# A change to a kernel

A Trainium2 kernel in Tile. Each change is traced through the code before it is run; then its result is given, and at the end why.

## The inputs

From the reference program:

~~~python
kernel_name = 'mk_decoder_postln_d1_seqx_r4_4fc5f6'
~~~

The reference program's inputs, by name, type and shape:

~~~text
x: float32 [2, 512, 1024]
ctx_4096: float32 [2, 1024, 1024]
L0_attn_wq: float32 [4096, 1024]
L0_attn_wk: float32 [1024, 1024]
L0_attn_wv: float32 [1024, 1024]
L0_attn_wo: float32 [1024, 4096]
L0_xattn_x1_scale: float32 [1]
L0_xattn_x1_zp: float32 [1]
L0_xattn_x2_scale: float32 [1]
L0_xattn_x2_zp: float32 [1]
L0_ffn_w_gate: float32 [2752, 1024]
L0_ffn_w_up: float32 [2752, 1024]
L0_ffn_w_down: float32 [1024, 2752]
~~~

## The kernel

This version passes the check below. Parts that the changes do not touch are left out, as marked.

~~~python
from contextlib import ExitStack
import concourse.bass as bass
import concourse.tile as tile
from concourse import mybir
from concourse.bass import ts
from concourse.masks import make_identity
from concourse._compat import with_exitstack
F32 = mybir.dt.float32
BF16 = mybir.dt.bfloat16
I32 = mybir.dt.int32
F32R = mybir.dt.float32r
AF = mybir.ActivationFunctionType
ALU = mybir.AluOpType
AX = mybir.AxisListType
PSUM = bass.MemoryType.PSUM
P = 128
B = 2
N = 512
NT = B * N
D = 1024
KC = D // P
NTT = NT // P
TPB = N // P
NQ = 32
NKV = 8
G = NQ // NKV
M = 1024
INTER = 2752
NCHUNK = INTER // P
REST = INTER - NCHUNK * P
HALF = 512
KH = KC // 2
NH = N // 2
Q4 = D // 4
LN_EPS = 1e-5
QSCALE = P ** -0.5
RND = 8388608.0
QMID = 128.0
MASKED = -3.0e38
def inverse_root(nc, pool, ve):
    sd = pool.tile([P, 1], F32, tag="ln_sd", name="ln_sd")
    nc.scalar.activation(sd, ve, AF.Sqrt)
    r0 = pool.tile([P, 1], F32, tag="ln_r0", name="ln_r0")
    nc.vector.reciprocal(r0, sd)
    c = pool.tile([P, 1], F32, tag="ln_c", name="ln_c")
    nc.vector.scalar_tensor_tensor(c, r0, r0, ve, ALU.mult, ALU.mult)
    nc.vector.tensor_scalar(c, c, -0.5, 1.5, ALU.mult, ALU.add)
    r = pool.tile([P, 1], F32, tag="ln_r", name="ln_r")
    nc.vector.tensor_tensor(r, r0, c, ALU.mult)
    return r
def layer_norm(nc, pool, x):
    stats = pool.tile([P, 2, 6], F32, tag="ln_stats", name="ln_stats")
    for h in range(2):
        nc.vector.bn_stats(stats[:, h, :], x[:, ts(h, HALF)])
    mv = pool.tile([P, 2], F32, tag="ln_mv", name="ln_mv")
    nc.vector.bn_aggr(mv, stats)
    ve = pool.tile([P, 1], F32, tag="ln_ve", name="ln_ve")
    nc.vector.tensor_scalar(ve, mv[:, 1:2], LN_EPS, None, ALU.add)
    r = inverse_root(nc, pool, ve)
# ... lines 60 to 72 stand in the diff
    s1, s2, s4 = (s[:, k] for k in range(3))
    nc.vector.tensor_tensor(s1, a21, a22, ALU.add)
    nc.vector.tensor_tensor(s2, s1, a11, ALU.subtract)
    nc.vector.tensor_tensor(a21, a11, a21, ALU.subtract)
    nc.vector.tensor_tensor(s4, a12, s2, ALU.subtract)
    return a11, a12, s4, a22, s1, s2, a21
def strassen(nc, psum, work, left, right, outs, name):
    c11, c12, c21, c22 = outs
    def product(ps, k, start):
        for c in range(KH):
            nc.tensor.matmul(ps, left[k - 1][:, c, :], right[k - 1][:, c, :],
                             start=start and c == 0, stop=c == KH - 1, skip_group_check=True)
    one, two = (psum.tile([P, NH], F32, tag="p", name=f"prod{h}_{name}") for h in range(2))
    p1, u2, u3 = (work.tile([P, NH], F32, tag=f"st{k}", name=f"st{k}_{name}", bufs=1) for k in range(3))
    product(one, 1, True)
    nc.scalar.copy(p1, one)
    yield
    product(two, 6, True)
    nc.vector.tensor_tensor(u2, two, p1, ALU.add)
    yield
    product(one, 2, False)
    nc.scalar.copy(c11, one)
    yield
    product(two, 7, False)
    nc.vector.tensor_tensor(u3, two, p1, ALU.add)
    yield
    three = psum.tile([P, NH], F32, tag="p", name=f"prod2_{name}")
    product(three, 5, True)
    nc.vector.tensor_tensor(c22, three, u3, ALU.add)
    yield
    product(two, 4, False)
    nc.vector.tensor_tensor(c21, two, p1, ALU.add)
    yield
    product(three, 3, False)
    nc.vector.tensor_tensor(c12, three, u2, ALU.add)
    yield
class Background:
    def __init__(self):
        self.queue = []
    def add(self, steps, share=1):
        self.queue.append([steps, share, 0])
    def step(self):
        while self.queue:
            item = self.queue[0]
            item[2] += 1
            if item[2] % item[1]:
                return
            try:
                next(item[0])
                return
            except StopIteration:
                self.queue.pop(0)
    def drain(self):
        while self.queue:
# ... lines 127 to 133 stand in the diff
        qpool = ctx.enter_context(tc.tile_pool(name="a_q", bufs=8))
        kvpool = ctx.enter_context(tc.tile_pool(name="a_kv", bufs=2))
        work = ctx.enter_context(tc.tile_pool(name="a_work", bufs=2))
        ps_s = ctx.enter_context(tc.tile_pool(name="ps_s", bufs=1, space=PSUM))
        ps_t = ctx.enter_context(tc.tile_pool(name="ps_t", bufs=1, space=PSUM))
        ps_o = ctx.enter_context(tc.tile_pool(name="ps_o", bufs=1, space=PSUM))
        groups = [(b, g) for b in range(B) for g in range(NKV)]
        STEPS = 6
        PAIRS = 1 + G // 2
        order = [(b, g, j) for b, g in groups for j in range(PAIRS)]
        weights, lefts, right = {}, {}, {}
        def load_weight(n):
            if n >= len(order):
                return
            _, g, j = order[n]
            w = wpool.tile([P, 2, KC, P], F32, tag="w", name=f"w_{n}")
            for h in range(2):
                src = (wv_d if h else wk_d)[g] if j == 0 else wq_d[g * G + 2 * (j - 1) + h]
                nc.sync.dma_start(out=w[:, h], in_=src)
            weights[n] = w
        def prepare(n):
            if n < len(order):
                lefts[n] = strassen_left(nc, wpool, weights[n], f"s_{n}")
        def load_x(b):
            xT = xbuf.tile([P, KC, N], F32, tag=f"x{b}", name=f"xT{b}")
            for c in range(KC):
                if b == 0 and c % 2 == 0:
                    for h, src in enumerate((wk_d, wv_d)):
                        nc.sync.dma_start(out=weights[0][:, h, c : c + 2], in_=src[0][:, c : c + 2])
                queue = nc.scalar if b == 0 else nc.sync
                queue.dma_start(out=xT[:, c, :], in_=xT_d[ts(c, P), ts(b, N)])
            return xT
# ... lines 166 to 172 stand in the diff
                for h in range(2):
                    nc.tensor.matmul(ps[h], weights[0][:, h, c], x0[:, c], start=c == 0, stop=c == KC - 1)
            for h in range(2):
                nc.scalar.copy(outs[h], ps[h])
            load_weight(2)
            prepare(1)
            right[0] = strassen_right(nc, tpool, x0, "t_0")
        def project(n):
            b, g, j = order[n]
            if j == 0:
                c1 = kT[b, g] = kvpool.tile([P, N], F32, tag="kT", name=f"kT_{n}")
                c2 = vT[b, g] = kvpool.tile([P, N], F32, tag="vT", name=f"vT_{n}", bufs=1)
            else:
                c1, c2 = (qpool.tile([P, N], F32, tag="qT", name=f"qT_{n}_{h}") for h in range(2))
                qT[b, g, 2 * j - 2], qT[b, g, 2 * j - 1] = c1, c2
            if n == 0:
                project_first((c1, c2))
                yield
                return
            outs = c1[:, :NH], c1[:, NH:], c2[:, :NH], c2[:, NH:]
            for k, _ in enumerate(strassen(nc, ps_p, work, lefts.pop(n), right[b], outs, n)):
                if k == 0:
                    prepare(n + 1)
                elif k == 5:
                    load_weight(n + 2)
                yield
        def transpose_v(b, g):
            ps = ps_t.tile([P, TPB, P], F32, tag="t", name=f"vtr_{b}_{g}")
            for i in range(TPB):
# ... lines 202 to 207 stand in the diff
                yield from project(m * PAIRS + j)
                if j == 0:
                    transpose_v(b, g)
                    yield
        def scores(b, g, i):
            s = work.tile([P, G, P], F32, tag="s", name=f"s_{b}_{g}_{i}")
            ps = ps_s.tile([P, G, 2 * P], F32, tag="s", name=f"ps_{b}_{g}_{i}")
            lo = max(i - 1, 0) * P
            width = (i + 1) * P - lo
            for h in range(G):
                nc.tensor.matmul(
                    ps[:, h, :width], qT[b, g, h][:, ts(i, P)], kT[b, g][:, lo : lo + width],
                    start=True, stop=True,
                )
# ... lines 222 to 228 stand in the diff
            top = work.tile([P, G], F32, tag="top", name=f"top_{b}_{g}_{i}")
            nc.vector.tensor_reduce(top, s, AX.X, ALU.max)
            nc.vector.tensor_scalar(top, top, -QSCALE, None, ALU.mult)
            total = work.tile([P, G], F32, tag="total", name=f"total_{b}_{g}_{i}")
            for h in range(G):
                nc.scalar.activation(
                    s[:, h, :], s[:, h, :], AF.Exp, bias=top[:, h : h + 1], scale=QSCALE,
                    accum_out=total[:, h : h + 1],
                )
            inv = work.tile([P, G], F32, tag="inv", name=f"inv_{b}_{g}_{i}")
            nc.vector.reciprocal(inv, total)
            nc.vector.tensor_tensor(s, s, inv.unsqueeze(2).to_broadcast([P, G, P]), ALU.mult)
            return s
        def transpose_p(b, g, i, s):
            ps = ps_t.tile([P, G, P], F32, tag="t", name=f"pt_{b}_{g}_{i}")
            for h in range(G):
                nc.tensor.transpose(ps[:, h, :], s[:, h, :], ident)
            cur = work.tile([P, G, P], F32, tag="cur", name=f"cur_{b}_{g}_{i}", bufs=1)
# ... lines 247 to 269 stand in the diff
            nc.vector.tensor_tensor(s2, s1, a11, ALU.subtract)
# ... lines 271 to 279 stand in the diff
            if m + 1 == NKV:
                x1 = load_x(1)
                right[1] = strassen_right(nc, tpool, x1, "t_1")
            rest = pieces(m + 1) if m + 1 < len(groups) else iter(())
            for i in range(TPB):
                s = scores(b, g, i)
# ... lines 286 to 296 stand in the diff
                complete.add(b)
def project_out(nc, b, xres, spaces, psum, kept, complete, wo_d, sums, x_d):
    respool, stream, work = spaces
    LAST = NKV // 2 - 1
    steps = [(q, k, s) for q in range(2) for k in (1, 6, 2, 7, 5, 4, 3) for s in range(LAST + 1)]
    steps[:8] = [(0, k, s) for k in (1, 6) for s in range(LAST)] + [(0, k, LAST) for k in (1, 6)]
    loaded = {}
    def load(n):
        if n >= len(steps):
            return
        q, k, s = steps[n]
        left = stream.tile([P, 2, 2, P], F32, tag="left", name=f"ol_{b}_{n}")
        nc.sync.dma_start(out=left, in_=kept[:, k - 1, ts(s, 2), :, ts(q, P)])
        right = stream.tile([P, 2, 2, HALF], F32, tag="right", name=f"or_{b}_{n}")
        src = wo_d[(0, 2, 3)[k - 1]] if k <= 3 else sums[:, k - 4]
        nc.sync.dma_start(out=right, in_=src[:, ts(s, 2)])
        loaded[n] = left, right
    while b and (b - 1, "tokens") not in complete:
        yield
    load(0)
    yield
    x = respool.tile([P, TPB, D], F32, tag="xres", name=f"xres{b}")
    for i in range(TPB):
        nc.sync.dma_start(out=x[:, i], in_=x_d[ts(b * TPB + i, P), :])
        xres[b * TPB + i] = x[:, i]
    for n, (q, k, s) in enumerate(steps):
        while n + 1 < len(steps) and steps[n + 1][2] == LAST and b not in complete:
            yield
        load(n + 1)
        left, right = loaded.pop(n)
        if s == 0:
            if k in (1, 6, 5):
                ps = psum.tile([P, HALF], F32, tag="p", name=f"y_{b}_{n}")
                if k == 1:
                    one = ps
                    p1, u2, u3 = (work.tile([P, HALF], F32, tag=f"y{j}", name=f"y{j}_{b}_{n}") for j in range(3))
                elif k == 6:
                    two = ps
                else:
                    three = ps
        ps = one if k in (1, 2) else three if k in (5, 3) else two
        for c in range(4):
            nc.tensor.matmul(
                ps, left[:, c // 2, c % 2], right[:, c // 2, c % 2],
                start=k in (1, 6, 5) and s == 0 and c == 0, stop=s == LAST and c == 3,
                skip_group_check=True,
            )
        if s == LAST:
            c11, c12, c21, c22 = (x[:, 2 * h + q, ts(e, HALF)] for h in range(2) for e in range(2))
            add = lambda out, in0, in1: nc.vector.tensor_tensor(out, in0, in1, ALU.add)
            if k == 1:
                nc.scalar.copy(p1, one)
# ... lines 349 to 360 left out
            else:
                add(u2, three, u2)
                add(c12, u2, c12)
                complete.add((b, q))
        yield
class Cross:
    def __init__(self, nc, consts, pools, xres, ctx_d, sc_d, spill):
        self.nc, self.pools, self.xres, self.ctx_d, self.spill = nc, pools, xres, ctx_d, spill
        self.ident, self.ident_bf, self.ones_bf = consts
        self.sc_d = sc_d
        self.a2, self.base = {}, {}
    def constants(self):
        nc, sc_d, one = self.nc, self.sc_d, self.pools[0]
# ... lines 374 to 380 left out
        nc.vector.tensor_tensor(self.s12, par[:, 0:1], par[:, 2:3], ALU.mult)
        self.c12 = c12 = one.tile([P, 2], F32, tag="c12", name="c12")
        for k in range(2):
            nc.vector.tensor_scalar(c12[:, k : k + 1], par[:, 2 * k + 1 : 2 * k + 2], -1.0, QMID, ALU.mult, ALU.add)
        self.kcc = one.tile([P, 1], F32, tag="kcc", name="kcc")
        nc.vector.scalar_tensor_tensor(self.kcc, c12[:, 0:1], float(M), c12[:, 1:2], ALU.mult, ALU.mult)
        self.down = one.tile([P, 1], F32, tag="down", name="down")
        nc.vector.memset(self.down, -(RND + QMID))
    def quantise(self, src, k, tmp, out, total=None):
        nc, inv, par = self.nc, self.inv, self.par
        nc.vector.tensor_scalar(tmp, src, inv[:, 2 * k : 2 * k + 1], par[:, 2 * k + 1 : 2 * k + 2], ALU.mult, ALU.add)
        nc.vector.tensor_scalar(tmp, tmp, 0.0, 255.0, ALU.max, ALU.min)
        nc.vector.tensor_scalar(tmp, tmp, RND, None, ALU.add)
        nc.scalar.activation(out, tmp, AF.Identity, bias=self.down, accum_out=total)
    def context(self, b):
        nc = self.nc
        one, raw, work, ps_p = self.pools
# ... lines 398 to 400 left out
        for c in range(KC):
            r = raw.tile([P, D], F32, tag="raw", name=f"raw_{b}_{c}")
            nc.sync.dma_start(out=r, in_=self.ctx_d[b, ts(c, P), :])
            a = one.tile([P, D], BF16, tag=f"a2_{c}", name=f"a2_{b}_{c}")
            self.quantise(r, 1, r, a)
            a2.append(a)
            yield
        base = self.base[b] = one.tile([P, D], F32, tag="base", name=f"base_{b}")
        for e in range(2):
            ps = ps_p.tile([P, HALF], F32, tag="p", name=f"cs_{b}_{e}")
            for c in range(KC):
                nc.tensor.matmul(ps, self.ones_bf, a2[c][:, ts(e, HALF)], start=c == 0, stop=c == KC - 1)
            nc.vector.tensor_scalar(base[:, ts(e, HALF)], ps, self.c12[:, 0:1], self.kcc, ALU.mult, ALU.add)
        yield
    def tokens(self, b, x2T, complete):
        nc, a2, base = self.nc, self.a2[b], self.base[b]
        one, raw, work, ps_p = self.pools
        for i in (0, 2, 1, 3):
            while (b, i % 2) not in complete:
                yield
            t = b * TPB + i
            x = self.xres[t]
            layer_norm(nc, work, x)
            tmp = raw.tile([P, D], F32, tag="raw", name=f"tmp_{t}")
            a1 = work.tile([P, D], BF16, tag="a1", name=f"a1_{t}", bufs=1)
            rows = work.tile([P, 1], F32, tag="rows", name=f"rows_{t}")
            self.quantise(x, 0, tmp, a1, rows)
            nc.vector.tensor_tensor(rows, rows, self.c12[:, 1:2], ALU.mult)
            yield
            a1T = work.tile([P, KC, P], BF16, tag="a1T", name=f"a1T_{t}", bufs=1)
            ps = ps_p.tile([P, KC, P], BF16, tag="p", name=f"q_{t}")
            for c in range(KC):
                nc.tensor.transpose(ps[:, c, :], a1[:, ts(c, P)], self.ident_bf)
            nc.scalar.copy(a1T, ps)
            yield
            for e in range(2):
                half = ts(e, HALF)
                ps = ps_p.tile([P, HALF], F32, tag="p", name=f"m_{t}_{e}")
                for c in range(KC):
                    nc.tensor.matmul(ps, a1T[:, c, :], a2[c][:, half], start=c == 0, stop=c == KC - 1)
                nc.vector.scalar_tensor_tensor(tmp[:, half], ps, rows, base[:, half], ALU.add, ALU.add)
                nc.vector.scalar_tensor_tensor(x[:, half], tmp[:, half], self.s12, x[:, half], ALU.mult, ALU.add)
            layer_norm(nc, work, x)
            yield
            for e in range(2):
                ps = ps_p.tile([P, KC // 2, P], F32, tag="p", name=f"x2_{t}_{e}")
                for c in range(KC // 2):
                    nc.tensor.transpose(ps[:, c, :], x[:, ts(e * (KC // 2) + c, P)], self.ident)
                nc.scalar.copy(x2T[:, ts(e, KC // 2), ts(i, P)], ps)
# ... lines 450 to 458 stand in the diff
        inter = ctx.enter_context(tc.tile_pool(name="c_inter", bufs=5))
        wdp = ctx.enter_context(tc.tile_pool(name="c_wd", bufs=3))
        wbig = ctx.enter_context(tc.tile_pool(name="c_gu", bufs=2))
        ps_gu = ctx.enter_context(tc.tile_pool(name="ps_gu", bufs=4, space=PSUM))
        ps_d = ctx.enter_context(tc.tile_pool(name="ps_d", bufs=2, space=PSUM))
        PER = NCHUNK + 1
        TAIL = 2
# ... lines 466 to 488 stand in the diff
            rows = P if m < NCHUNK else REST
            if rows < P:
                nc.gpsimd.memset(w[rows:], 0.0)
            nc.sync.dma_start(out=w[:rows], in_=wd_d[m * P : m * P + rows, :])
        def split(u):
            hi, lo = (wdp.tile([P, D], F32R, tag=tag, name=f"{tag}_{u}") for tag in ("hi", "lo"))
            nc.scalar.copy(hi, raw[u])
            nc.vector.tensor_tensor(lo, raw[u], hi.bitcast(F32), ALU.subtract)
            halves[u] = (hi, lo)
        def activate(u, g, up, h, g_to=None):
            n = g.shape[-1]
            if u not in acts:
                acts[u] = inter.tile([P, N], F32R, tag="act", name=f"act_{u}")
            act = acts[u] if h is None else acts[u][:, ts(h, NH)]
            a = work.tile([P, N], F32, tag="a", name=f"sg_{u}_{h}")[:, :n]
            nc.scalar.activation(a, g, AF.Sigmoid, scale=1.0 / 128.0)
            if g_to is None:
                g_to = g
            nc.vector.tensor_tensor(g_to, g, a, ALU.mult)
            g = g_to
            nc.vector.scalar_tensor_tensor(g, g, 1.0 / 128.0, up, ALU.mult, ALU.mult)
            nc.vector.tensor_scalar(g, g, -128.0, 127.0, ALU.max, ALU.min)
            a = work.tile([P, N], F32, tag="a", name=f"mag_{u}_{h}")[:, :n]
            r = work.tile([P, N], F32, tag="r", name=f"rnd_{u}_{h}", bufs=1)[:, :n]
            nc.scalar.activation(a, g, AF.Abs)
            nc.scalar.activation(g, g, AF.Sign)
            nc.vector.tensor_scalar(r, a, RND, RND, ALU.add, ALU.subtract)
            nc.vector.tensor_tensor(a, r, a, ALU.is_gt)
            nc.vector.tensor_tensor(r, r, a, ALU.subtract)
            nc.vector.tensor_tensor(act, r, g, ALU.mult)
        def gate_up_tiles(u, h=None):
            n = N if h is None else NH
            return [work.tile([P, N], F32, tag=tag, name=f"{tag}_{u}_{h}")[:, :n] for tag in ("g", "u")]
        def rest_unit(u, b, h=None):
            n, cols = (N, slice(None)) if h is None else (NH, ts(h, NH))
            g, up = gate_up_tiles(u, h)
            nc.gpsimd.memset(g[REST:], 0.0)
            nc.gpsimd.memset(up[REST:], 0.0)
            ps = ps_gu.tile([P, N], F32, tag="p", name=f"rest_{u}_{h}")[:, :n]
            for c in range(KC):
                nc.tensor.matmul(ps, left[u][:, c], x2T[b][:, c, cols], start=c == 0, stop=c == KC - 1)
            nc.scalar.copy(g[:REST], ps[:REST])
            nc.scalar.copy(up[:REST], ps[REST:])
            activate(u, g, up, h)
        def whole_unit(u, b, h):
            pg, pu = (ps_gu.tile([P, NH], F32, tag="p", name=f"whole{k}_{u}_{h}") for k in range(2))
            for ps, w in zip((pg, pu), left[u]):
                for c in range(KC):
# ... lines 537 to 549 stand in the diff
                nc.vector.tensor_copy(acc[t][:, ts(e, HALF)], ps)
# ... lines 551 to 577 stand in the diff
            shift = work.tile([P, 1], F32, tag="shift", name=f"shift_{t}")
# ... lines 579 to 595 stand in the diff
                outs = g[:, :NH], g[:, NH:], up[:, :NH], up[:, NH:]
                for k, _ in enumerate(strassen(nc, ps_gu, work, left.pop(u), right[b], outs, u)):
                    if k == (0 if m == 0 else 3):
                        for args in todo:
                            down(*args)
                        todo = []
                    between(k)
                activate(u, g, up, None)
            split(u)
            if m % 2:
                assert not todo
# ... lines 607 to 626 stand in the diff
    const = ctx.enter_context(tc.tile_pool(name="const", bufs=1))
    resid = ctx.enter_context(tc.tile_pool(name="resid", bufs=1))
    stream = ctx.enter_context(tc.tile_pool(name="stream", bufs=2))
    y_work = ctx.enter_context(tc.tile_pool(name="y_work", bufs=1))
    ident = const.tile([P, P], F32, tag="ident", name="ident")
    make_identity(nc, ident)
    ident_bf = const.tile([P, P], BF16, tag="ident_bf", name="ident_bf")
    nc.vector.tensor_copy(ident_bf, ident)
    ones_bf = const.tile([P, P], BF16, tag="ones_bf", name="ones_bf")
    nc.gpsimd.memset(ones_bf, 1.0)
    ones = const.tile([P, P], F32, tag="ones", name="ones")
    nc.gpsimd.memset(ones, 1.0)
    mask = const.tile([P, P], F32, tag="mask", name="mask")
    nc.gpsimd.affine_select(
        out=mask, in_=ones, compare_op=ALU.is_ge, fill=0.0, base=0, pattern=[[-1, P]], channel_multiplier=1
    )
    mask_i = const.tile([P, P], I32, tag="mask_i", name="mask_i")
    nc.vector.tensor_copy(mask_i, mask)
    keep_cur = const.tile([P, P], F32, tag="keep_cur", name="keep_cur")
# ... lines 646 to 655 stand in the diff
    scratch = ctx.enter_context(tc.tile_pool(name="scratch", bufs=1, space=bass.MemoryType.DRAM))
    pools = (
        ctx.enter_context(tc.tile_pool(name="b_one", bufs=1)),
        ctx.enter_context(tc.tile_pool(name="b_raw", bufs=1)),
        ctx.enter_context(tc.tile_pool(name="b_work", bufs=2)),
        ctx.enter_context(tc.tile_pool(name="ps_p", bufs=2, space=PSUM)),
    )
    spill = {t: scratch.tile([P, D], F32, tag=f"spill{t}", name=f"spill{t}") for t in range(TPB)}
    kept = [scratch.tile([P, 7, NKV, 2, NH], F32, tag=f"kept{b}", name=f"kept{b}") for b in range(B)]
# ... lines 665 to 670 stand in the diff
    def cross_tokens(b):
        x2T[b] = xbuf.tile([P, KC, N], F32, tag=f"x{b}", name=f"x2T{b}")
        yield from cross.tokens(b, x2T[b], complete)
        complete.add((b, "tokens"))
    def sum_output_weights(pool):
        steps = [(g, j, q) for g in range(NKV) for j in range(2) for q in range(2)]
        def load(g, j, q):
            w = pool.tile([P, 4, Q4], F32, tag="w", name=f"wo_{g}_{j}_{q}")
            nc.sync.dma_start(out=w, in_=wo[:, :, g, j, ts(q, Q4)].rearrange("k p e -> p k e"))
            return w
        ahead = load(*steps[0])
        for n, (g, j, q) in enumerate(steps):
            w = ahead
# ... lines 684 to 696 stand in the diff
        def load(m, k):
            w = pool.tile([P, 2, 2, 2, P], F32, tag="w", name=f"raw_{m}_{k}")
            for h in range(2):
                for j in range(2):
                    c = j * KH + k
                    nc.sync.dma_start(out=w[:, h, j], in_=wgu[m, :, h, c : c + 2])
            return w
        ahead = load(*steps[0])
        for n, (m, k) in enumerate(steps):
            w = ahead
            if n + 1 < len(steps):
                ahead = load(*steps[n + 1])
# ... lines 709 to 721 stand in the diff
        if (b, g, i) == (0, 2, 0) and calls[0] % 3 == 1:
            behind.add(cross.context(0), 3)
        if (b, g, i) == (1, 0, 1) and calls[0] % 3 == 1:
            behind.add(output(0, ps_y))
            behind.add(output(1, pools[3]))
            aside.add(cross_tokens(0))
# ... lines 728 to 745 stand in the diff
        elif k != 3:
# ... lines 747 to 753 stand in the diff
    from concourse.bass_utils import run_bass_kernel_spmd
    a = {k: np.asarray(v) for k, v in inputs.items()}
    x = a["x"].reshape(NT, D)
    def heads(w, n):
        return w.reshape(n, P, KC, P).transpose(0, 3, 2, 1)
    gu = np.stack([a["L0_ffn_w_gate"], a["L0_ffn_w_up"]]).reshape(2, INTER, KC, P)
    wgu = gu[:, : NCHUNK * P].reshape(2, NCHUNK, P, KC, P).transpose(1, 4, 0, 3, 2)
    wgu_rest = gu[:, NCHUNK * P :].reshape(2 * REST, KC, P).transpose(2, 1, 0)
    wd = a["L0_ffn_w_down"].T
    arrays = {
        "x": x,
        "xT": x.T,
        "ctx": a["ctx_4096"],
        "wq": heads(a["L0_attn_wq"], NQ),
        "wk": heads(a["L0_attn_wk"], NKV),
        "wv": heads(a["L0_attn_wv"], NKV),
        "wo": a["L0_attn_wo"].T.reshape(NKV, 2, 2, P, 2, HALF).transpose(1, 4, 3, 0, 2, 5).reshape(4, P, NKV, 2, HALF),
        "s1": a["L0_xattn_x1_scale"],
        "z1": a["L0_xattn_x1_zp"],
        "s2": a["L0_xattn_x2_scale"],
        "z2": a["L0_xattn_x2_zp"],
        "wgu": wgu,
        "wgu_rest": wgu_rest,
        "wd": wd,
    }
    arrays = {f"in_{k}_dram": np.ascontiguousarray(v) for k, v in arrays.items()}
    nc = bacc.Bacc("TRN2", target_bir_lowering=False, num_devices=1, dynamic_dma_scratch_size=1024)
    args = [
        nc.dram_tensor(k, v.shape, mybir.dt.from_np(v.dtype), kind="ExternalInput").ap()
        for k, v in arrays.items()
    ]
    args.append(nc.dram_tensor("out_dram", (NT, D), F32, kind="ExternalOutput").ap())
    with tile.TileContext(nc) as tc:
        decoder_layer(tc, *args)
    r = run_bass_kernel_spmd(nc, [arrays], core_ids=[0])
    return r.results[0]["out_dram"].reshape(B, N, D)
~~~

## The check

Each version is built for the chip and then run in the instruction-level simulator with its race detector on. The run must end, and the outputs must be finite and agree with the reference within bounds. A version can fail by a data race, a semaphore race, a deadlock, NaN or inf, wrong values, a read of memory that it has not written, or a refusal by the build. The simulator fills memory that was never written with NaN and refuses most reads of bytes that still belong to an earlier tile. Tile gives a tile its slot at its first write; tiles of one tag take their slots in the order in which the code first writes them, while other ready work may be reordered; a deadlock over slots is found when the kernel is built.

## Change 1, to the kernel above

~~~diff
--- before.py
+++ after.py
@@ -60,13 +60,13 @@
     nc.vector.tensor_scalar(x, x, mv[:, 0:1], r, ALU.subtract, ALU.mult)
 def strassen_right(nc, pool, x, name):
     b11, b12, b21, b22 = (x[:, ts(k, KH), ts(n, NH)] for k in range(2) for n in range(2))
-    t = pool.tile([P, 3, KH, NH], F32, tag="t", name=name)
-    t1, t2, t4 = (t[:, k] for k in range(3))
+    t = pool.tile([P, 4, KH, NH], F32, tag="t", name=name)
+    t1, t2, t3, t4 = (t[:, k] for k in range(4))
     nc.vector.tensor_tensor(t1, b12, b11, ALU.subtract)
     nc.vector.tensor_tensor(t2, b22, t1, ALU.subtract)
-    nc.vector.tensor_tensor(b12, b22, b12, ALU.subtract)
+    nc.vector.tensor_tensor(t3, b22, b12, ALU.subtract)
     nc.vector.tensor_tensor(t4, b21, t2, ALU.subtract)
-    return b11, b21, b22, t4, t1, t2, b12
+    return b11, b21, b22, t4, t1, t2, t3
 def strassen_left(nc, pool, w, name):
     a11, a12, a21, a22 = (w[:, h, ts(k, KH)] for h in range(2) for k in range(2))
     s = pool.tile([P, 3, KH, P], F32, tag="s", name=name)
@@ -127,7 +127,7 @@
             for _ in self.queue.pop(0)[0]:
                 pass
 def attention(nc, tc, consts, xbuf, tpool, ps_p, dram, kept, complete, between):
-    ident, mask_i, keep_cur, keep_prev = consts
+    ident, mask_i, keep_cur = consts
     xT_d, wq_d, wk_d, wv_d = dram
     with ExitStack() as ctx:
         wpool = ctx.enter_context(tc.tile_pool(name="a_w", bufs=2))
@@ -166,7 +166,7 @@
         weights[0] = wpool.tile([P, 2, KC, P], F32, tag="w", name="w_0")
         x0 = load_x(0)
         load_weight(1)
-        qT, kT, vT, v = {}, {}, {}, {}
+        qT, kT, vT, v, vd = {}, {}, {}, {}, {}
         def project_first(outs):
             ps = [ps_p.tile([P, N], F32, tag="p", name=f"first{h}") for h in range(2)]
             for c in range(KC):
@@ -202,6 +202,8 @@
                 nc.tensor.transpose(ps[:, i, :], vT[b, g][:, ts(i, P)], ident)
             v[b, g] = kvpool.tile([P, TPB, P], F32, tag="v", name=f"v_{b}_{g}")
             nc.scalar.copy(v[b, g], ps)
+            vd[b, g] = kvpool.tile([P, TPB - 1, P], F32, tag="vd", name=f"vd_{b}_{g}")
+            nc.vector.tensor_tensor(vd[b, g], v[b, g][:, 1:], v[b, g][:, : TPB - 1], ALU.subtract)
         def pieces(m):
             b, g = groups[m]
             for j in range(PAIRS):
@@ -222,7 +224,7 @@
             if i == 0:
                 nc.gpsimd.memset(s, MASKED)
             else:
-                nc.vector.tensor_copy(s, ps[:, :, 0:P])
+                nc.scalar.copy(s, ps[:, :, 0:P])
             nc.vector.copy_predicated(
                 s, mask_i.unsqueeze(1).to_broadcast([P, G, P]), ps[:, :, width - P : width]
             )
@@ -247,23 +249,24 @@
             if i == 0:
                 nc.vector.tensor_copy(cur, ps)
                 return cur, None
-            prev = work.tile([P, G, P], F32, tag="prev", name=f"prev_{b}_{g}_{i}", bufs=1)
+            both = work.tile([P, G, P], F32, tag="both", name=f"both_{b}_{g}_{i}", bufs=1)
             nc.vector.tensor_tensor(cur, ps, keep_cur.unsqueeze(1).to_broadcast([P, G, P]), ALU.mult)
-            nc.vector.tensor_tensor(prev, ps, keep_prev.unsqueeze(1).to_broadcast([P, G, P]), ALU.mult)
-            return cur, prev
+            nc.scalar.copy(both, ps)
+            return cur, both
         outputs = {}
-        def weigh(b, g, i, cur, prev):
+        def weigh(b, g, i, cur, both):
             ps = ps_o.tile([P, G, P], F32, tag="o", name=f"o_{b}_{g}_{i}")
-            nc.tensor.matmul(ps, v[b, g][:, i, :], cur, start=True, stop=prev is None)
-            if prev is not None:
-                nc.tensor.matmul(ps, v[b, g][:, i - 1, :], prev, start=False, stop=True)
             if i == 0:
-                outputs[b, g] = work.tile([P, 4, 2, NH], F32, tag="oT", name=f"oT_{b}_{g}")
+                nc.tensor.matmul(ps, v[b, g][:, 0, :], cur, start=True, stop=True)
+            else:
+                nc.tensor.matmul(ps, v[b, g][:, i - 1, :], both, start=True, stop=False)
+                nc.tensor.matmul(ps, vd[b, g][:, i - 1, :], cur, start=False, stop=True)
             half, place = divmod(i, 2)
-            nc.scalar.copy(outputs[b, g][:, ts(half, 2), :, ts(place, P)], ps.rearrange("p (k j) t -> p k j t", k=2))
+            if place == 0:
+                outputs[b, g, half] = work.tile([P, 2, 2, NH], F32, tag=f"oT{half}", name=f"oT_{b}_{g}_{half}", bufs=2 - half)
+            nc.scalar.copy(outputs[b, g, half][:, :, :, ts(place, P)], ps.rearrange("p (k j) t -> p k j t", k=2))
         def keep(b, g):
-            o = outputs[b, g]
-            a11, a12, a21, a22 = (o[:, k] for k in range(4))
+            a11, a12, a21, a22 = (outputs[b, g, h][:, k] for h in range(2) for k in range(2))
             t = work.tile([P, 3, 2, NH], F32, tag="oS", name=f"oS_{b}_{g}", bufs=1)
             s4, s1, s2 = (t[:, k] for k in range(3))
             nc.vector.tensor_tensor(s1, a21, a22, ALU.add)
@@ -271,9 +274,11 @@
             nc.vector.tensor_tensor(a21, a11, a21, ALU.subtract)
             nc.vector.tensor_tensor(s4, a12, s2, ALU.subtract)
             to = kept[b]
-            for k, src in ((slice(0, 2), o[:, 0:2]), (slice(3, 4), o[:, 3:4]), (slice(4, 6), t[:, 1:3]),
-                           (slice(6, 7), o[:, 2:3]), (slice(2, 3), t[:, 0:1])):
-                nc.sync.dma_start(out=to[:, k, g], in_=src)
+            nc.sync.dma_start(out=to[:, 0:2, g], in_=outputs[b, g, 0])
+            nc.sync.dma_start(out=to[:, 3, g], in_=a22)
+            nc.sync.dma_start(out=to[:, 4:6, g], in_=t[:, 1:3])
+            nc.sync.dma_start(out=to[:, 6, g], in_=a21)
+            nc.sync.dma_start(out=to[:, 2, g], in_=s4)
         for _ in pieces(0):
             pass
         for m, (b, g) in enumerate(groups):
@@ -286,11 +291,11 @@
                 for _ in range(4):
                     next(rest, None)
                 between(b, g, i)
-                cur, prev = transpose_p(b, g, i, s)
+                cur, both = transpose_p(b, g, i, s)
                 between(b, g, i)
                 for _ in range(STEPS - 4 if i < TPB - 1 else STEPS * TPB):
                     next(rest, None)
-                weigh(b, g, i, cur, prev)
+                weigh(b, g, i, cur, both)
                 between(b, g, i)
             keep(b, g)
             if g == NKV - 1:
@@ -450,9 +455,19 @@
             if t in self.spill:
                 nc.sync.dma_start(out=self.spill[t], in_=x)
             yield
-def feed_forward(nc, tc, xres, spill, x2T, tpool, gate_up, wd_d, pools, out, between):
+def load_factors(nc, w, gate_up, m):
     wgu_d, rest_d, sums = gate_up
-    raw_pool = pools[1]
+    if m == NCHUNK:
+        rest = w.rearrange("p a c i -> p (a c) i")[:, :KC]
+        nc.sync.dma_start(out=rest, in_=rest_d)
+        return rest
+    nc.sync.dma_start(out=w[:, 0:2], in_=wgu_d[m, :, 0].rearrange("p (j c) i -> p j c i", j=2))
+    nc.sync.dma_start(out=w[:, 2], in_=wgu_d[m, :, 1, KH:])
+    nc.sync.dma_start(out=w[:, 3:7], in_=sums[m])
+    return [w[:, k] for k in (0, 1, 5, 2, 3, 4, 6)]
+def feed_forward(nc, tc, ident, xres, spill, x2T, tpool, early, gate_up, wd_d, pools, stream, out, between):
+    wgu_d = gate_up[0]
+    _, raw_pool, b_work, ps_p = pools
     with ExitStack() as ctx:
         accp = ctx.enter_context(tc.tile_pool(name="c_acc", bufs=1))
         work = ctx.enter_context(tc.tile_pool(name="c_work", bufs=2))
@@ -466,23 +481,15 @@
         units = [(b, m) for b in range(B) for m in range(PER)]
         split_at = len(units) - TAIL
         acc, left, raw, halves, acts = {}, {}, {}, {}, {}
-        def load_factors(u):
-            m = units[u][1]
+        def load_unit(u):
             w = wbig.tile([P, 7, KH, P], F32, tag="wbig", name=f"wgu_{u}")
-            if m == NCHUNK:
-                rest = w.rearrange("p a c i -> p (a c) i")[:, :KC]
-                nc.sync.dma_start(out=rest, in_=rest_d)
-                return rest
-            nc.sync.dma_start(out=w[:, 0:2], in_=wgu_d[m, :, 0].rearrange("p (j c) i -> p j c i", j=2))
-            nc.sync.dma_start(out=w[:, 2], in_=wgu_d[m, :, 1, KH:])
-            nc.sync.dma_start(out=w[:, 3:7], in_=sums[m])
-            return [w[:, k] for k in (0, 1, 6, 2, 3, 4, 5)]
+            left[u] = load_factors(nc, w, gate_up, units[u][1])
         def load_tail():
             u = split_at
             w = wbig.tile([P, 2 * KC, P], F32, tag="wbig", name="wtail")
             nc.sync.dma_start(out=w, in_=wgu_d[NCHUNK - 1].rearrange("p h c i -> p (h c) i"))
             left[u] = w[:, :KC], w[:, KC:]
-            left[u + 1] = load_factors(u + 1)
+            load_unit(u + 1)
         def load_down(u):
             m = units[u][1]
             w = raw[u] = wdp.tile([P, D], F32, tag="wd", name=f"wd_{u}", bufs=1)
@@ -537,13 +544,16 @@
                     nc.tensor.matmul(ps, w[:, c], x2T[b][:, c, ts(h, NH)], start=c == 0, stop=c == KC - 1)
             g, _ = gate_up_tiles(u, h)
             activate(u, pg, pu, h, g)
+        def down_parts(ps, us, i, e, start, stop):
+            parts = [(acts[v], half) for v in us for half in halves[v]]
+            for k, (act, half) in enumerate(parts):
+                nc.tensor.matmul(ps, act[:, ts(i, P)], half[:, ts(e, HALF)],
+                                 start=start and k == 0, stop=stop and k == len(parts) - 1)
         def down(us, i, e):
             b, m = units[us[0]]
             t = b * TPB + i
             ps = ps_d.tile([P, HALF], F32, tag="d", name=f"d_{us[0]}_{i}_{e}")
-            parts = [(acts[v], half) for v in us for half in halves[v]]
-            for k, (act, half) in enumerate(parts):
-                nc.tensor.matmul(ps, act[:, ts(i, P)], half[:, ts(e, HALF)], start=k == 0, stop=k == len(parts) - 1)
+            down_parts(ps, us, i, e, True, True)
             if m == 0:
                 if e == 0:
                     acc[t] = accp.tile([P, D], F32, tag=f"acc{i}", name=f"acc{t}")
@@ -551,27 +561,26 @@
             else:
                 nc.vector.tensor_tensor(acc[t][:, ts(e, HALF)], ps, acc[t][:, ts(e, HALF)], ALU.add)
             if us[-1] % PER == NCHUNK and e == 1:
-                finish(t)
-        def finish(t):
-            y = acc[t]
-            if t in spill:
-                x = work.tile([P, D], F32, tag="fin_x", name=f"fin_x_{t}", bufs=1)
+                x = stream.tile([P, 2, 2, HALF], F32, tag="right", name=f"fin_x_{t}").rearrange("p a b c -> p (a b c)")[:, :D]
                 nc.sync.dma_start(out=x, in_=spill[t])
-            else:
-                x = xres[t]
+                finish(t, x, [acc[t]])
+        def finish(t, x, sums):
             a = wdp.tile([P, D], F32, tag="wd", name=f"fin_{t}", bufs=1)
-            r = raw_pool.tile([P, D], F32, tag="raw", name=f"fin_r_{t}")
-            nc.scalar.activation(a, y, AF.Abs, scale=128.0)
-            nc.scalar.activation(y, y, AF.Sign)
-            nc.vector.tensor_scalar(r, a, 128.0, RND, ALU.min, ALU.add)
-            nc.vector.scalar_tensor_tensor(a, r, RND, a, ALU.subtract, ALU.is_gt)
-            nc.vector.scalar_tensor_tensor(r, r, RND, a, ALU.subtract, ALU.subtract)
-            nc.vector.tensor_tensor(r, r, y, ALU.mult)
+            r, m = (raw_pool.tile([P, 2, D], BF16, tag="raw", name=f"fin_r_{t}")[:, k] for k in range(2))
+            sign = b_work.tile([P, D], BF16, tag="a1", name=f"fin_s_{t}", bufs=1)
+            for k, y in enumerate(sums):
+                part = ts(k, D // len(sums))
+                nc.scalar.activation(a[:, part], y, AF.Abs, scale=128.0)
+                nc.scalar.activation(sign[:, part], y, AF.Sign)
+            nc.vector.tensor_scalar(r, a, RND, RND, ALU.add, ALU.subtract)
+            nc.vector.tensor_tensor(m, r, a, ALU.is_gt)
+            nc.vector.tensor_tensor(r, r, m, ALU.subtract)
+            nc.vector.scalar_tensor_tensor(r, r, 128.0, sign, ALU.min, ALU.mult)
             total = work.tile([P, 1], F32, tag="total", name=f"total_{t}")
             nc.vector.scalar_tensor_tensor(x, r, 127.0, x, ALU.min, ALU.add, accum_out=total)
             mean = work.tile([P, 1], F32, tag="mean", name=f"mean_{t}")
             nc.vector.tensor_scalar(mean, total, -1.0 / D, None, ALU.mult)
-            nc.scalar.activation(y, x, AF.Square, bias=mean, accum_out=total)
+            nc.scalar.activation(acc[t], x, AF.Square, bias=mean, accum_out=total)
             ve = work.tile([P, 1], F32, tag="ve", name=f"ve_{t}")
             nc.vector.tensor_scalar(ve, total, 1.0 / D, LN_EPS, ALU.mult, ALU.add)
             rs = inverse_root(nc, work, ve)
@@ -579,17 +588,16 @@
             nc.vector.tensor_tensor(shift, mean, rs, ALU.mult)
             nc.scalar.activation(x, x, AF.Identity, bias=shift, scale=rs)
             nc.sync.dma_start(out=out[ts(t, P), :], in_=x)
-        left[0] = load_factors(0)
-        right, todo = {}, []
+        left[0], right = early
+        right, todo = {0: right}, []
         for u, (b, m) in enumerate(units[:split_at]):
             load_down(u)
             if u + 1 < split_at:
-                left[u + 1] = load_factors(u + 1)
+                load_unit(u + 1)
             else:
                 load_tail()
-            if m == 0:
-                right[b] = strassen_right(nc, tpool, x2T[b], f"t2_{b}")
             if m == NCHUNK:
+                right[b + 1] = strassen_right(nc, tpool, x2T[b + 1], f"t2_{b + 1}")
                 rest_unit(u, b)
             else:
                 g, up = gate_up_tiles(u)
@@ -607,20 +615,28 @@
                 todo = [((u - 1, u), i, e) for i in range(TPB) for e in range(2)]
         for h in range(2):
             where = [(i, e) for i in range(h * TPB // 2, (h + 1) * TPB // 2) for e in range(2)]
+            ps = {}
             for u in range(split_at, len(units)):
                 if h == 0:
                     load_down(u)
-                if u == len(units) - 1:
-                    rest_unit(u, 1, h)
-                else:
+                if u == split_at:
                     whole_unit(u, 1, h)
                     for args in todo:
                         down(*args)
                     todo = []
+                else:
+                    rest_unit(u, 1, h)
+                    for k, (i, e) in enumerate(where):
+                        pool, tag = (ps_d, "d") if k < 2 else (ps_p, "p")
+                        ps[i, e] = pool.tile([P, HALF], F32, tag=tag, name=f"d_{h}_{k}")
+                        nc.tensor.matmul(ps[i, e], ident, acc[TPB + i][:, ts(e, HALF)], start=True, stop=False)
+                        down_parts(ps[i, e], [split_at], i, e, False, False)
                 if h == 0:
                     split(u)
             for i, e in where:
-                down((split_at, split_at + 1), i, e)
+                down_parts(ps[i, e], [split_at + 1], i, e, False, True)
+                if e == 1:
+                    finish(TPB + i, xres[TPB + i], [ps[i, 0], ps[i, 1]])
 @with_exitstack
 def decoder_layer(ctx, tc, x, xT, ctx_kv, wq, wk, wv, wo, s1, z1, s2, z2, wgu, wgu_rest, wd, out):
     nc = tc.nc
@@ -646,10 +662,6 @@
     nc.gpsimd.affine_select(
         out=keep_cur, in_=ones, compare_op=ALU.is_ge, fill=0.0, base=0, pattern=[[1, P]], channel_multiplier=-1
     )
-    keep_prev = const.tile([P, P], F32, tag="keep_prev", name="keep_prev")
-    nc.gpsimd.affine_select(
-        out=keep_prev, in_=ones, compare_op=ALU.is_gt, fill=0.0, base=0, pattern=[[-1, P]], channel_multiplier=1
-    )
     xres = {}
     xbuf = ctx.enter_context(tc.tile_pool(name="xbuf", bufs=1))
     tpool = ctx.enter_context(tc.tile_pool(name="tpool", bufs=1))
@@ -665,6 +677,7 @@
     cross = Cross(nc, (ident, ident_bf, ones_bf), pools, xres, ctx_kv, (s1, z1, s2, z2), spill)
     behind, aside, ahead = Background(), Background(), Background()
     x2T, sums, complete = {}, [], set()
+    gate_up = wgu, wgu_rest, sums
     wo_sums = scratch.tile([P, 4, NKV, 2, HALF], F32, tag="wo_sums", name="wo_sums")
     def output(b, psum):
         return project_out(nc, b, xres, (resid, stream, y_work), psum, kept[b], complete, wo, wo_sums, x)
@@ -684,13 +697,14 @@
             if n + 1 < len(steps):
                 ahead = load(*steps[n + 1])
             b11, b12, b21, b22 = (w[:, k] for k in range(4))
-            t = pool.tile([P, 4, Q4], F32, tag="s", name=f"wo_sum_{g}_{j}_{q}")
-            t4, t1, t2, t3 = (t[:, k] for k in range(4))
+            t = pool.tile([P, 3, Q4], F32, tag="s", name=f"wo_sum_{g}_{j}_{q}")
+            t4, t1, t2 = (t[:, k] for k in range(3))
             nc.vector.tensor_tensor(t1, b12, b11, ALU.subtract)
             nc.vector.tensor_tensor(t2, b22, t1, ALU.subtract)
-            nc.vector.tensor_tensor(t3, b22, b12, ALU.subtract)
+            nc.vector.tensor_tensor(b12, b22, b12, ALU.subtract)
             nc.vector.tensor_tensor(t4, b21, t2, ALU.subtract)
-            nc.sync.dma_start(out=wo_sums[:, :, g, j, ts(q, Q4)], in_=t)
+            nc.sync.dma_start(out=wo_sums[:, 0:3, g, j, ts(q, Q4)], in_=t)
+            nc.sync.dma_start(out=wo_sums[:, 3, g, j, ts(q, Q4)], in_=b12)
             yield
     def sum_weights(pool):
         steps = [(m, k) for m in range(NCHUNK) for k in range(0, KH, 2)]
@@ -709,13 +723,14 @@
             if k == 0:
                 sums.append(scratch.tile([P, 4, KH, P], F32, tag=f"sums{m}", name=f"sums{m}"))
             a11, a12, a21, a22 = (w[:, h, j] for h in range(2) for j in range(2))
-            s = pool.tile([P, 4, 2, P], F32, tag="s", name=f"sum_{m}_{k}")
-            s1_, s2_, s3_, s4_ = (s[:, q] for q in range(4))
+            s = pool.tile([P, 3, 2, P], F32, tag="s", name=f"sum_{m}_{k}")
+            s1_, s2_, s4_ = (s[:, q] for q in range(3))
             nc.vector.tensor_tensor(s1_, a21, a22, ALU.add)
             nc.vector.tensor_tensor(s2_, s1_, a11, ALU.subtract)
-            nc.vector.tensor_tensor(s3_, a11, a21, ALU.subtract)
+            nc.vector.tensor_tensor(a21, a11, a21, ALU.subtract)
             nc.vector.tensor_tensor(s4_, a12, s2_, ALU.subtract)
-            nc.sync.dma_start(out=sums[m][:, :, k : k + 2], in_=s)
+            nc.sync.dma_start(out=sums[m][:, 0:3, k : k + 2], in_=s)
+            nc.sync.dma_start(out=sums[m][:, 3, k : k + 2], in_=a21)
             yield
     def in_attention(b, g, i):
         calls[0] += 1
@@ -728,18 +743,27 @@
         behind.step()
         if calls[0] % 3 == 0:
             aside.step()
+            if b and g == NKV - 1 and (0, "tokens") in complete and not early:
+                prepare_feed_forward()
         if calls[0] % 3 == 0 and (b or g or i):
             ahead.step()
             if b:
                 ahead.step()
+    early = []
+    def prepare_feed_forward():
+        w = xbuf.tile([P, 7, KH, P], F32, tag="x1", name="wgu_0")
+        early.append(load_factors(nc, w, gate_up, 0))
+        early.append(strassen_right(nc, tpool, x2T[0], "t2_0"))
     calls = [0]
     with tc.tile_pool(name="s_prep", bufs=2) as prep, tc.tile_pool(name="ps_y", bufs=2, space=PSUM) as ps_y:
         ahead.add(sum_output_weights(prep))
         ahead.add(sum_weights(prep))
-        attention(nc, tc, (ident, mask_i, keep_cur, keep_prev), xbuf, tpool, pools[3],
+        attention(nc, tc, (ident, mask_i, keep_cur), xbuf, tpool, pools[3],
                   (xT, wq, wk, wv), kept, complete, in_attention)
         aside.drain()
         ahead.drain()
+    if not early:
+        prepare_feed_forward()
     def in_feed_forward(k):
         if k in (1, 5):
             aside.step()
@@ -747,7 +771,7 @@
             behind.step()
     aside.add(cross.context(1))
     aside.add(cross_tokens(1))
-    feed_forward(nc, tc, xres, spill, x2T, tpool, (wgu, wgu_rest, sums), wd, pools, out, in_feed_forward)
+    feed_forward(nc, tc, ident, xres, spill, x2T, tpool, early, gate_up, wd, pools, stream, out, in_feed_forward)
 def kernel(**inputs):
     import numpy as np
     import concourse.bacc as bacc
~~~

### Trace

1. Hunks in order.
   - `strassen_right`: tile `t` grows from 3 to 4 slices; t3 gets its own bytes and `b12` stays intact.
   - `attention`: `keep_prev` is dropped; new tag `vd` in `kvpool`; one copy moves to ScalarE; `prev` becomes `both`; `weigh` is rewritten; `oT` splits into `oT0` (bufs 2) and `oT1` (bufs 1); `keep` issues five separate DMAs.
   - `load_factors` is hoisted, with index list `(0, 1, 5, 2, 3, 4, 6)`.
   - `down_parts` is split out; `finish(t, x, sums)` is rewritten with BF16 temporaries in tags `raw` and `a1`; `fin_x` moves into the stream tag `right`.
   - Unit 0's factors and `t2_0` are prepared early in xbuf tag `x1`; `right[b + 1]` is made at m == NCHUNK.
   - Tail: four PSUM accumulators in `ps_d` and `ps_p`, seeded through `ident`.
   - `sum_output_weights` and `sum_weights` write their third difference in place and issue two DMAs.

2. Strassen operands. `product` takes left[k-1] and right[k-1]. The new right list is b11, b21, b22, t4, t1, t2, t3, the same order as before. In `sum_weights`, slots 0:3 hold s1, s2, s4 and slot 3 holds a21 (a11 - a21, formed after s1 used a21). `w[:, 3:7]` is then s1, s2, s4, s3, and the list gives a11, a12, s4, a22, s1, s2, s3. That matches `strassen_left`. For `wo_sums`, `sums[:, k - 4]` needs t4, t1, t2, t3; the tile holds t4, t1, t2 and b12 holds t3. It matches.

3. `weigh`. `both` is the whole transposed P and `cur` its masked part, so v[i-1]·both + (v[i] - v[i-1])·cur equals v[i-1]·prev + v[i]·cur, given that the removed mask was the strict complement. `vd` index i-1 is v[i] - v[i-1], for i = 1..3 within 3 slices. `vd` is written in `transpose_v` before any `weigh` of that group. For i = 0 only `cur` is used. Flags: first matmul start, second stop, on one whole bank.

4. `keep`. `outputs[b, g, half]` is created at place 0, i = 0 and i = 2, and both halves are filled by i = 3. The DMA targets 0:2, 3, 4:6, 6 and 2 cover the seven old places with the same sources. `oT1` with one buffer is rewritten at i = 2 of the next group, after its DMAs were issued; nothing later reads the old tile.

5. Space in attention, in bytes per partition:
   - const 3072, resid 16384, stream 20480, y_work 6144, xbuf 32768, tpool 16384;
   - b_one about 20736, b_raw 4096, b_work 4672, prep 14336;
   - a_w 28672, a_q 16384, a_kv 13312, a_work 29888.
   
   The sum is about 227328. Against 224 KiB less the 1024-byte scratch, 228352, it fits by about 1 KiB. The feed-forward phase comes to about 226600, less than before. PSUM stays at 8 banks in each phase.

6. Early preparation. The condition is `b and g == NKV - 1 and (0, "tokens") in complete`. At group (1, 7), `rest` is `iter(())`, so all projections reading the old `x1` and `t_1` tiles are already issued. Is `sums[0]` filled? Before that point `ahead` has had 31 + 56 steps and 74 suffice for everything. x2T[1], the next `x1` tile, is first written after 9 context steps and several token steps, around unit 6, while the readers of `wgu_0` are in unit 0. No slot cycle there. `left[0], right = early` followed by `{0: right}` binds correctly.

7. `right[1]` at u = 21. `rest_unit` makes no `between` call, so as many background steps precede it as preceded the old place at u = 22. For u = 43 the loop does not run, so no index 2 is asked for.

8. `finish` arithmetic. r is an integer in BF16, exact up to 256; larger values are cut by `min 128`. The floor correction m is 0 or 1, sign is -1, 0 or 1, and `min 127` follows. `total` stays fp32. The arithmetic holds.

9. `finish` storage. The line is `r, m = (raw_pool.tile([P, 2, D], BF16, tag="raw", name=f"fin_r_{t}")[:, k] for k in range(2))`. Is this one tile with two halves? The `tile(...)` call stands inside the generator's element expression, so it is evaluated for k = 0 and again for k = 1. r is half 0 of a first tile, m is half 1 of a second.
   Slots: `raw_pool` is pools[1], `b_raw` with `bufs=1`, and the call gives no override. Tag `raw` has one 4096-byte slot.
   Trip t = 0, called from `down` at u = 22 with us = (20, 21), i = 0, e = 1:
   - `tensor_scalar(r, a, RND, RND, ...)` first writes tile 1, which takes the slot.
   - `tensor_tensor(m, r, a, ALU.is_gt)` first writes tile 2, which needs the same slot, so tile 1 must be released first.
   - Tile 1's release waits for all its accessors, among them `tensor_tensor(r, r, m, ALU.subtract)`, the following min/mult, and the add into x.
   - That subtract reads m, so it waits for the is_gt write.
   
   The is_gt write waits for tile 1's release, the release waits for the subtract, and the subtract waits for the is_gt. This is a cycle that no reordering opens. The shared name is no separate refusal: `prod0_1` and the like already occur in both attention and feed-forward.

10. Remaining places. `fin_x` in `right` is loaded only for t = 0..3, which have `spill`; `[:, :D]` lies within 2048 columns. In the tail, `ps_d` gives two banks and `ps_p` two; each accumulator starts with the identity matmul, takes unit 42's parts, then unit 43's, and stops. The h = 1 accumulators follow h = 0's Abs and Sign reads. `acc` is overwritten by Square only after the identity matmul reads it. These close.

11. Weighing. The only fault found is step 9: two live tiles of tag `raw` over one slot, each needing the other, on the first `finish`. It is certain on every schedule, and since slots are given at build, the build is expected to find the deadlock before any value is computed.

Verdict before the run: it deadlocks (chance of passing: 4 in 100).

### Result

The version deadlocked.

~~~text
DeadlockException: Deadlock detected!
Tile fin_x_2_9677 (needed by I-9678, InstDMACopy from kernel.py::565) is waiting for a slot of tag 'right' of pool 'stream' (bufs=2); all of that tag's slots are held by fin_x_0_9589, fin_x_1_9633.
Tile fin_r_0_9593 (needed by I-9598, InstTensorTensor from kernel.py::576) is waiting for a slot of tag 'raw' of pool 'b_raw' (bufs=1); all of that tag's slots are held by fin_r_0_9592.
Tile fin_1_9635 (needed by I-9639, InstActivation from kernel.py::573) is waiting for a slot of tag 'wd' of pool 'c_wd' (bufs=1); all of that tag's slots are held by fin_0_9591.
Tile fin_s_1_9638 (needed by I-9640, InstActivation from kernel.py::574) is waiting for a slot of tag 'a1' of pool 'b_work' (bufs=1); all of that tag's slots are held by fin_s_0_9594.
Tile d_22_1_0_9915 (needed by I-9916, InstMatmult from kernel.py::550) is waiting for a slot of tag 'd' of pool 'ps_d' (bufs=2); all of that tag's slots are held by d_22_0_0_9902, d_22_0_1_9909.
Tile act_27_10219 (needed by I-10232, InstTensorTensor from kernel.py::525) is waiting for a slot of tag 'act' of pool 'c_inter' (bufs=5); all of that tag's slots are held by act_22_9784, act_23_9851, act_24_9970, act_25_10037, act_26_10152.
Tile rnd_28_None_10341 (needed by I-10344, InstTensorScalarPtr from kernel.py::522) is waiting for a slot of tag 'r' of pool 'c_work' (bufs=1); all of that tag's slots are held by rnd_27_None_10226.
Tile g_29_None_10358 (needed by I-10379, InstTensorCopy from kernel.py::94) is waiting for a slot of tag 'g' of pool 'c_work' (bufs=2); all of that tag's slots are held by g_27_None_10176, g_28_None_10243.
Tile st1_30_10430 (needed by I-10441, InstTensorTensor from kernel.py::91) is waiting for a slot of tag 'st1' of pool 'c_work' (bufs=1); all of that tag's slots are held by st1_29_10363.
[cut]
~~~

## Trying a fix

Step 9 found this fault. The message's second line is its cycle: `fin_r_0_9593`, needed by the is_gt write I-9598, waits for the one slot of `raw` in `b_raw`, held by `fin_r_0_9592`. The printed waits of `fin_x_2`, `fin_1` and `fin_s_1` stem from that stalled `finish`; the message is cut. One tile call, sliced twice, is needed.

~~~diff
--- before.py
+++ after.py
@@ -567,5 +567,6 @@
         def finish(t, x, sums):
             a = wdp.tile([P, D], F32, tag="wd", name=f"fin_{t}", bufs=1)
-            r, m = (raw_pool.tile([P, 2, D], BF16, tag="raw", name=f"fin_r_{t}")[:, k] for k in range(2))
+            rm = raw_pool.tile([P, 2, D], BF16, tag="raw", name=f"fin_r_{t}")
+            r, m = (rm[:, k] for k in range(2))
             sign = b_work.tile([P, D], BF16, tag="a1", name=f"fin_s_{t}", bufs=1)
             for k, y in enumerate(sums):
~~~

With one tile of 4096 bytes, the subtract and the is_gt write share a slot that is already held, so nothing waits for its own release. The space total is unchanged. The other generator expressions around tile calls feed tags with two or more slots. What remains is a second fault that the deadlock hid: slots shared with background work in `raw` and `a1`, or the tail's four accumulators in `ps_d` and `ps_p`. Chance of passing: 80 in 100.

The patched version passed the check.

The run confirms that the patch cures the fault, with nothing of the change given up; the patched version was not run on a chip. The cycle is the message's second listed wait, not its "second line", which names `fin_x_2`. The forecast's "feed tags with two or more slots" is false: `p1, u2, u3` use one-slot tags, safe because `st{k}` differs per item. No other place needs mending.

## Why change 1 failed

The deciding rule is that a tile takes its slot at its first write and gives it up after all accesses. It comes from the stated check and from how Tile releases a tile; the count of two tiles comes from the code. Before the change, `finish` made one `raw` tile, r, in a single call and kept the comparison's result in `a`, a tile of the other tag `wd`, so no instruction of `finish` needed two tiles of one single-slot tag.

On a chip. The build stops while the instructions are being ordered, so no program exists and nothing reaches a chip.

The trace in hindsight. Step 9 decided it, and the message and the passing run of the patched version bear it out. Its "no override" and one slot of 4096 bytes agree with the code.

Step 6's "31 + 56 steps and 74 suffice" holds: `ahead` steps once per tile in b = 0 except at tile (0, 0, 0), which gives 31, and twice per tile in the first seven groups of b = 1, which gives 56. The need is 32 + 42 = 74, which 87 meets.

Step 1 errs in one detail: only unit 0's factors go into xbuf tag `x1`, while `t2_0` is made in `tpool`. The verdict does not rest on it. The totals in step 5 rest partly on left-out lines; the patched version's pass shows that the tiles fit, not the exact sums.

To carry over. When a change replaces separate temporaries by halves of one tile, check that `tile()` is evaluated once: inside a generator's element it runs per item, and with `bufs=1` two tiles of one tag needed by one instruction cannot both have a slot.
